# A change to a kernel

A Trainium2 kernel in raw Bass. Each change is traced through the code before it is run; then its result is given, and at the end why.

## The inputs

The reference program's inputs, by name, type and shape:

~~~text
L0_attn_x: float32 [1, 2048, 128]
L0_attn_time_decay: float32 [128, 1]
L0_attn_time_first: float32 [128, 1]
L0_attn_time_mix: float32 [1, 1, 128]
L0_attn_Wk: float32 [128, 128]
L0_attn_Wv: float32 [128, 128]
L0_attn_Wr: float32 [128, 128]
L0_attn_Wo: float32 [128, 128]
L0_ffn_Wg: float32 [128, 8]
L0_ffn_bg: float32 [8]
L0_ffn_W1: float32 [8, 128, 512]
L0_ffn_b1: float32 [8, 512]
L0_ffn_W2: float32 [8, 512, 128]
L0_ffn_b2: float32 [8, 128]
L0_ffn_Ws1: float32 [1, 128, 512]
L0_ffn_bs1: float32 [1, 512]
L0_ffn_Ws2: float32 [1, 512, 128]
L0_ffn_bs2: float32 [1, 128]
L0_c: float32 [1, 128]
L0_wmod: float32 [128, 768]
L1_attn_Wq: float32 [128, 128]
L1_attn_bq: float32 [128]
L1_attn_Wk: float32 [128, 128]
L1_attn_bk: float32 [128]
L1_attn_Wv: float32 [128, 128]
L1_attn_bv: float32 [128]
L1_ffn_router_w: float32 [8, 128]
L1_ffn_wg: float32 [8, 128, 512]
L1_ffn_wu: float32 [8, 128, 512]
L1_ffn_wd: float32 [8, 512, 128]
L1_c: float32 [1, 128]
L1_wmod: float32 [128, 768]
~~~

## The kernel

This version passes the check below. Parts that the changes do not touch are left out, as marked.

~~~python
from contextlib import ExitStack, contextmanager
import concourse.bass as bass
from concourse import mybir
F32 = mybir.dt.float32
BF16 = mybir.dt.bfloat16
I32 = mybir.dt.int32
ALU = mybir.AluOpType
ACT = mybir.ActivationFunctionType
AX = mybir.AxisListType
D = 128
NT = 2048
TB = 512
NB = NT // TB
NTILE = NT // 128
E = 8
F = 512
FC = F // 128
H = 16
DK = D // H
CAP = int(1.25 * NT / E)
LN_EPS = 1e-5
BIG = 3.0e38
# ... lines 23 to 28 left out
def blk(b, n=TB):
    return slice(b * n, (b + 1) * n)
# ... lines 31 to 54 left out
def ln_vector(dve, S, link, k, mean_ps, scale, shift):
    def center(b):
        dve.wait_ge(S.ln_mean, 4 * k + b + 1)
        dve.tensor_tensor(S.xc[:, blk(b)], S.xT[:, blk(b)], mean_ps[b % 2][:, :], ALU.subtract).then_inc(S.ln_centered, 1)
    center(0)
    center(1)
    for b in range(NB):
# ... lines 62 to 64 left out
        dve.tensor_scalar(S.hT[:, 1 + b * TB:1 + (b + 1) * TB], S.sd[:, blk(b)], shift, None, ALU.add).then_inc(S.h_ready, 1)
# ... lines 66 to 71 left out
def make_link(eng, sem):
    done = [0]
    def link(ins):
        done[0] += 1
        ins.then_inc(sem, 1)
        eng.wait_ge(sem, done[0])
    return link
def stage_mix(nc, S, A):
    with ExitStack() as ctx:
        sb = lambda n, s, d=F32: ctx.enter_context(nc.sbuf_tensor(n, s, d))
        ps = lambda n: ctx.enter_context(nc.psum_tensor(n, [128, TB], F32))
# ... lines 83 to 91 left out
        sum_kv = sb("sum_kv", [128, NT + 1])
        sum_k = sb("sum_k", [128, NT + 1])
# ... lines 94 to 100 left out
        decay, first, one_m_tm = small[:, 0:1], small[:, 1:2], small[:, 2:3]
# ... lines 102 to 109 left out
        def _(sp):
# ... lines 111 to 118 left out
        def _(pe):
            pe.wait_ge(w_in, 32)
            pe.wait_ge(silu_done, 1)
            for layer in range(2):
                for j in range(6):
                    last = pe.matmul(o_ps[:, 6 * layer + j:6 * layer + j + 1], wmod[:, layer, blk(j, 128)],
                                     silu_c[:, layer:layer + 1], start=True, stop=True)
            last.then_inc(mod_mm, 1)
            ln_tensor(pe, S, 0, mean_ps, var_ps)
            for b in range(NB + 1):
                if b < NB:
# ... lines 130 to 132 left out
                    for j, bank in enumerate((k_ps, v_ps, r_ps)):
                        pe.matmul(bank[:, :], wmix[:, j, :], xm[:, b % 2, :], start=True, stop=True).then_inc(kvr_ready, 1)
# ... lines 135 to 140 left out
        def _(act):
            act.wait_ge(S.cols_in, 16)
            act.activation(c_exp, S.cols[:, C0:C1 + 1], ACT.Exp, scale=-1.0).then_inc(c_exped, 1)
            act.activation(first, S.cols[:, TF:TF + 1], ACT.Exp).then_inc(coef, 1)
# ... lines 145 to 157 left out
        def _(dve):
# ... lines 159 to 168 left out
            link(dve.tensor_scalar(c_exp, c_exp, 1.0, None, ALU.add))
            link(dve.reciprocal(c_exp, c_exp))
            dve.tensor_tensor(silu_c, S.cols[:, C0:C1 + 1], c_exp, ALU.mult).then_inc(silu_done, 1)
            dve.tensor_scalar(one_m_tm, S.cols[:, TM:TM + 1], -1.0, 1.0, ALU.mult, ALU.add).then_inc(S.x_ready, NB)
            dve.wait_ge(S.x_ready, NB)
            dve.wait_ge(coef, 3)
            link(dve.tensor_scalar(decay_row[:, :], decay_row[:, :], decay, None, ALU.add))
# ... lines 176 to 178 left out
            for c in (CA, CB):
                link(dve.tensor_scalar(mods[:, :, c], mods[:, :, c], 1.0, None, ALU.add))
            for g in (GA, GB):
                sign, size = small[:, 8:10], small[:, 10:12]
                link(dve.tensor_scalar(sign, mods[:, :, g], 0.0, 2.0, ALU.is_ge, ALU.mult))
                link(dve.tensor_scalar(sign, sign, -1.0, None, ALU.add))
# ... lines 185 to 189 left out
            def add_to_x(b):
                dve.wait_ge(o_ready, b + 1)
                dve.scalar_tensor_tensor(S.xT[:, blk(b)], o_ps[:, :], S.mod[:, GA:GA + 1], S.xT[:, blk(b)],
                                         ALU.mult, ALU.add).then_inc(S.x_ready, 1)
            for b in range(NB):
# ... lines 195 to 197 left out
                dve.scalar_tensor_tensor(xm[:, b % 2, :], h_block(S, b), S.cols[:, TM:TM + 1], mix_t[:, :],
                                         ALU.mult, ALU.add).then_inc(xm_ready, 1)
# ... lines 200 to 208 left out
                new = slice(1 + b * TB, 1 + (b + 1) * TB)
                old = slice(b * TB, (b + 1) * TB)
                link(dve.tensor_tensor_scan(sum_k[:, new], decay_row[:, :], ke, sum_k[:, b * TB:b * TB + 1],
                                            ALU.mult, ALU.add))
                link(dve.tensor_tensor_scan(sum_kv[:, new], decay_row[:, :], kv[:, :], sum_kv[:, b * TB:b * TB + 1],
                                            ALU.mult, ALU.add))
                link(dve.scalar_tensor_tensor(wk[:, :], ke, first, sum_k[:, old], ALU.mult, ALU.add))
                link(dve.scalar_tensor_tensor(wkv[:, :], kv[:, :], first, sum_kv[:, old], ALU.mult, ALU.add))
                link(dve.tensor_scalar(wk[:, :], wk[:, :], 1e-9, None, ALU.add))
                link(dve.scalar_tensor_tensor(wk[:, :], r_exp[:, b % 2, :], 1.0, wk[:, :], ALU.add, ALU.mult))
# ... lines 219 to 224 left out
def router_tensor(pe, S, logits_ps, router_w, h_done, done):
    for t in range(NTILE):
        pe.wait_ge(S.h_ready, h_done + t // (NTILE // NB) + 1)
        last = pe.matmul(logits_ps[:, blk(t, E)], h_tile(S, t), router_w, start=True, stop=True)
    last.then_inc(done, 1)
def top2_vector(dve, S, link, R, to_exp, exped):
    wide = lambda a: a.unsqueeze(2).to_broadcast([128, NTILE, E])
    rev = S.rev.unsqueeze(1).to_broadcast([128, NTILE, E])
    link(dve.tensor_reduce(R.m[:, :], R.p[:, :, :], AX.X, ALU.max))
    dve.tensor_tensor(R.p[:, :, :], R.p[:, :, :], wide(R.m[:, :]), ALU.subtract).then_inc(to_exp, 1)
    dve.wait_ge(exped, 1)
    link(dve.tensor_reduce(R.m[:, :], R.p[:, :, :], AX.X, ALU.add))
    link(dve.reciprocal(R.m[:, :], R.m[:, :]))
    link(dve.tensor_tensor(R.p[:, :, :], R.p[:, :, :], wide(R.m[:, :]), ALU.mult))
    def pick(src, top, hot):
        link(dve.tensor_reduce(top, src, AX.X, ALU.max))
        link(dve.tensor_tensor(hot, src, wide(top), ALU.is_equal))
        link(dve.tensor_tensor(hot, hot, rev, ALU.mult))
        link(dve.tensor_reduce(R.m[:, :], hot, AX.X, ALU.max))
        link(dve.tensor_tensor(hot, hot, wide(R.m[:, :]), ALU.is_equal))
    pick(R.p[:, :, :], R.top1[:, :], R.sel[:, :, :])
    link(dve.scalar_tensor_tensor(R.rest[:, :, :], R.sel[:, :, :], -2.0, R.p[:, :, :], ALU.mult, ALU.add))
    pick(R.rest[:, :, :], R.top2[:, :], R.hot[:, :, :])
    link(dve.tensor_tensor(R.sel[:, :, :], R.sel[:, :, :], R.hot[:, :, :], ALU.add))
class Routing:
    def __init__(self, sb, k):
        self.p = sb(f"rt{k}_p", [128, NTILE, E])
        self.sel = sb(f"rt{k}_sel", [128, NTILE, E])
        self.hot = sb(f"rt{k}_hot", [128, NTILE, E])
        self.rest = sb(f"rt{k}_rest", [128, NTILE, E])
        self.gate = sb(f"rt{k}_gate", [128, E, NTILE])
        self.m = sb(f"rt{k}_m", [128, NTILE])
        self.top1 = sb(f"rt{k}_top1", [128, NTILE])
        self.top2 = sb(f"rt{k}_top2", [128, NTILE])
def stage_gelu_moe(nc, S, A):
    NE = E + 1
    gates_d = A["gates0"]
    with ExitStack() as ctx:
        sb = lambda n, s, d=F32: ctx.enter_context(nc.sbuf_tensor(n, s, d))
        ps = lambda n: ctx.enter_context(nc.psum_tensor(n, [128, TB], F32))
# ... lines 265 to 268 left out
        ones_rows = sb("ones_rows", [NTILE, 128])
        gT = sb("gT", [NE, NT])
# ... lines 271 to 274 left out
        gB = [sb(f"gB_{p}", [128, NT]) for p in range(2)]
# ... lines 276 to 280 left out
        logits_ps = y_ps[0][:, 0:NTILE * E]
# ... lines 282 to 293 left out
        def _(sp):
# ... lines 295 to 297 left out
            def load_weights(e, p):
                sp.dma_start(w1[p][:, :], A["w1_0"][bass.ds(e, 1), :, :].rearrange("e p f -> (e p) f")).then_inc(w_in[p], 16)
                sp.dma_start(w2[p][:, :, :], A["w2_0"][bass.ds(e, 1), :, :].rearrange("e p (c d) -> (e p) c d", c=FC)).then_inc(w_in[p], 16)
                sp.dma_start(b1[p][:, :], A["b1_0"][bass.ds(e, 1), :, :].rearrange("e p f -> (e p) f")).then_inc(w_in[p], 16)
            def load_gate(e, p):
                sp.dma_start(gB[p][:, :], gates_d[bass.ds(e, 1), :].to_broadcast([128, NT])).then_inc(w_in[p], 16)
# ... lines 304 to 316 left out
            with sp.Fori(2, E, 2) as e:
# ... lines 318 to 321 left out
        def _(pe):
# ... lines 323 to 349 left out
            with pe.Fori(0, E // 2) as i:
# ... lines 351 to 354 left out
        def _(act):
# ... lines 356 to 365 left out
            with act.Fori(0, E // 2) as i:
# ... lines 367 to 370 left out
        def _(dve):
# ... lines 372 to 380 left out
            link(dve.tensor_tensor(R.p[:, :, :], logits_ps.rearrange("p (t e) -> p t e", e=E),
                                   bgB[:, :].unsqueeze(1).to_broadcast([128, NTILE, E]), ALU.add))
# ... lines 383 to 394 left out
            with dve.Fori(0, E // 2) as i:
# ... lines 396 to 399 left out
            for b in range(NB):
                dve.scalar_tensor_tensor(S.xT[:, blk(b)], y_ps[b][:, :], S.mod[:, GB:GB + 1], S.xT[:, blk(b)],
                                         ALU.mult, ALU.add).then_inc(S.x_ready, 1)
# ... lines 403 to 405 left out
KP = DK * len(Q_PARTS)
KM = KP + 3
VW = DK + 1
def stage_qkv(nc, S, A):
    with ExitStack() as ctx:
        sb = lambda n, s, d=F32: ctx.enter_context(nc.sbuf_tensor(n, s, d))
        ps = lambda n: ctx.enter_context(nc.psum_tensor(n, [128, TB], F32))
# ... lines 413 to 415 left out
        parts = sb("parts_sb", [128, 2, 3, TB], BF16)
        mean_ps = [ps("mean3a"), ps("mean3b")]
        var_ps = [ps("var3a"), ps("var3b")]
        qk_ps = [ps("qk0"), ps("qk1")]
        v_ps = [ps("v0"), ps("v1")]
        sem = S.sem
        w_in, qk_mm, full_done, part1, rest_done, part2, part3 = (
            sem("w_in3"), sem("qk_mm"), sem("full_done"), sem("part1"), sem("rest_done"), sem("part2"), sem("part3"))
        parts_out = [sem("q_parts_out"), sem("k_parts_out")]
        v_mm, v_done, tdone = sem("v_mm"), sem("v_done"), sem("tdone3")
        block = ctx.enter_context(nc.Block())
        @block.sync
        def _(sp):
            sp.dma_start(wqkv[:, :, :], A["wqkv"]).then_inc(w_in, 16)
            sp.dma_start(bvB[:, :], A["bv"].to_broadcast([128, D])).then_inc(w_in, 16)
            sp.dma_start(S.kop[KP:KM, :, :], A["one_rows"]).then_inc(S.ones_in, 16)
            for n in range(2 * NB):
                sp.wait_ge(part3, n + 1)
                sp.dma_start(A["qk_parts"][n % 2].rearrange("s p t -> p s t")[:, :, blk(n // 2)],
                             parts[:, n % 2, :, :]).then_inc(parts_out[n % 2], 16)
            for q_or_k in parts_out:
                sp.wait_ge(q_or_k, 16 * NB)
            for rest, heads in enumerate((slice(0, QUAD), slice(QUAD, H))):
                for j, (op, which) in enumerate(((S.qop, Q_PARTS), (S.kop, K_PARTS))):
                    for r, s in enumerate(which):
                        sp.dma_start(op[DK * r:DK * (r + 1), heads, :],
                                     A["qk_parts"][j, s].rearrange("(h d) t -> d h t", d=DK)[:, heads, :]).then_inc(S.ops_in[rest], 16)
        @block.tensor
        def _(pe):
            ln_tensor(pe, S, 2, mean_ps, var_ps)
            pe.wait_ge(w_in, 32)
            for b in range(NB):
                pe.wait_ge(S.h_ready, 2 * NB + b + 1)
                for j in range(2):
                    n = 2 * b + j
                    if n >= 2:
                        pe.wait_ge(full_done, n - 1)
                    pe.matmul(qk_ps[j][:, :], wqkv[:, j, :], h_block(S, b), start=True, stop=True).then_inc(qk_mm, 1)
                if b >= 2:
                    pe.wait_ge(v_done, b - 1)
                for u in range(TB // 128):
                    last = pe.matmul(v_ps[b % 2][:, blk(u, 128)], h_tile(S, 4 * b + u), wqkv[:, 2, :], start=True, stop=True)
                last.then_inc(v_mm, 1)
        @block.scalar
        def _(act):
            ln_scalar(act, S, 2, var_ps)
            for n in range(2 * NB):
                act.wait_ge(full_done, n + 1)
                if n >= 2:
                    act.wait_ge(parts_out[n % 2], 16 * (n // 2))
                act.activation(parts[:, n % 2, 0, :], full[:, n % 2, :], ACT.Copy).then_inc(part1, 1)
                act.wait_ge(rest_done, n + 1)
                act.activation(parts[:, n % 2, 1, :], full[:, n % 2, :], ACT.Copy).then_inc(part2, 1)
        @block.vector
        def _(dve):
            link = make_link(dve, tdone)
            link(dve.memset(S.v_all[:, :, :, DK:VW], 1.0))
            ln_vector(dve, S, link, 2, mean_ps, S.mod[:, 6 + CA:7 + CA], S.mod[:, 6 + SA:7 + SA])
            dve.wait_ge(w_in, 32)
            for b in range(NB):
                for j in range(2):
                    n = 2 * b + j
                    dve.wait_ge(qk_mm, n + 1)
                    if n >= 2:
                        dve.wait_ge(part3, n - 1)
                    x = full[:, n % 2, :]
                    dve.tensor_scalar(x, qk_ps[j][:, :], S.cols[:, BQ + j:BQ + j + 1], None, ALU.add).then_inc(full_done, 1)
                dve.wait_ge(v_mm, b + 1)
                dve.tensor_tensor(S.v_all[:, 4 * b:4 * b + 4, :, 0:DK],
                                  v_ps[b % 2][:, :].rearrange("p (t h d) -> p t h d", t=4, d=DK),
                                  bvB[:, :].rearrange("p (h d) -> p h d", d=DK).unsqueeze(1).to_broadcast([128, 4, H, DK]),
                                  ALU.add).then_inc(v_done, 1)
                for j in range(2):
                    n = 2 * b + j
                    x = full[:, n % 2, :]
                    dve.wait_ge(part1, n + 1)
                    dve.tensor_tensor(x, x, parts[:, n % 2, 0, :], ALU.subtract).then_inc(rest_done, 1)
                for j in range(2):
                    n = 2 * b + j
                    dve.wait_ge(part2, n + 1)
# ... lines 496 to 524 stand in the diff
def stage_attention(nc, S, A):
    with ExitStack() as ctx:
        sb = lambda n, s, d=F32: ctx.enter_context(nc.sbuf_tensor(n, s, d))
        ps = lambda n, w=TB: ctx.enter_context(nc.psum_tensor(n, [128, w], F32))
        mask, masked = S.sd[:, 0:MW], (S.sd[:, MW:2 * MW], S.xc[:, MW:2 * MW])
        o_sb = S.xc[:, 0:2 * TB].rearrange("p (a t) -> p a t", a=2)
        chunk_max = sb("chunk_max", [128, QUAD, NTILE, 2])
        causal_t = sb("causal_t", [128, 2, 128], BF16)
        neg_max = sb("neg_max", [128, QUAD, 4])
        max_rest = sb("max_rest", [QUAD * 4, 128])
        max_parts = sb("max_parts", [QUAD * 4, 2, 3, 128], BF16)
        probs = sb("probs", [128, 2, QUAD, TB])
        v_quad = sb("v_quad", [128, NTILE, QUAD, VW])
        max_ps = [ps("max0", MW), ps("max1", MW)]
        st_ps = [ps(f"st{n}") for n in range(3)]
        o_ps = ps("o_acc")
        qop = S.qop[:, :, :].rearrange("p h t -> p (h t)")
        kop = S.kop[:, :, :].rearrange("p h t -> p (h t)")
        sem = S.sem
        mask_in, causal_in = sem("mask_in"), sem("causal_in")
        scores_ready = sem("scores_ready")
        max_bank_free = sem("max_bank_free")
        max_stored, neg_max_ready, max_parts_ready = sem("max_stored"), sem("neg_max"), sem("max_parts")
        max_rows_in = [sem("max_rows_in0"), sem("max_rows_in1")]
        st_ready = sem("st_ready")
        st_free = sem("st_free")
        probs_free = sem("probs_free")
        v_ready, o_out = sem("v_ready"), [sem("o_out0"), sem("o_out1")]
        o_free = sem("o_free")
        block = ctx.enter_context(nc.Block())
        last_step = [max(s for s, x in enumerate(STEPS) if x[0] == g) for g in range(NB)]
        plan = chunks_by_step()
        @block.sync
        def _(sp):
            sp.dma_start(mask, A["causal"]).then_inc(mask_in, 16)
            sp.dma_start(causal_t[:, :, :], A["causal_t"]).then_inc(causal_in, 16)
            def max_rows(i, g):
                sp.wait_ge(max_parts_ready, NB * i + g + 1)
                rows = A["max_rows"][g, :, bass.ds(QUAD * i, QUAD), :]
                sp.dma_start(rows.rearrange("s j (t q) -> (j t) s q", q=128),
                             max_parts[:, g % 2, :, :]).then_inc(max_stored, 16)
                sp.wait_ge(max_stored, i * (16 * NB) + 16 * (g + 1))
                sp.dma_start(S.qop[KP:KM, bass.ds(QUAD * i, QUAD), blk(g)], rows).then_inc(max_rows_in[g % 2], 16)
            def store(i, g):
                sp.wait_ge(o_free, NB * i + g + 2)
# ... lines 570 to 583 stand in the diff
        def _(pe):
            pe.wait_ge(S.ones_in, 16)
            pe.wait_ge(causal_in, 16)
            pe.wait_ge(S.const_in, 32)
            @contextmanager
            def quad_offset(i, s):
                if isinstance(i, int):
                    yield i * (QUAD * NT)
                    return
                reg = pe.alloc_register(f"quad_offset{s}")
                pe.reg_mov(reg, i * (QUAD * NT))
                yield pe.snap(reg, min_val=0, max_val=(NQ - 2) * QUAD * NT)
                pe.free_register(reg)
# ... lines 597 to 634 stand in the diff
                for j in range(QUAD):
                    last = pe.matmul(o_ps[32 * j:32 * j + VW, off:TB], v_quad[:, kt, j, :], probs[:, s % 2, j, off:TB],
# ... lines 637 to 654 stand in the diff
            quad(NQ - 1, False)
        @block.vector
        def _(dve):
            dve.memset(chunk_max[:, :, :, :], -BIG).then_inc(max_bank_free, 2)
            dve.memset(v_quad[:, 0, 0, 0:1], 0.0).then_inc(st_free, 3)
            dve.memset(o_ps[:, :], 0.0).then_inc(o_free, 1)
            dve.memset(v_quad[:, 0, 0, 1:2], 0.0).then_inc(probs_free, 2)
# ... lines 662 to 700 stand in the diff
        @block.scalar
        def _(act):
            def quad(i, first):
                for s, (g, kt, off) in enumerate(STEPS):
                    act.wait_ge(probs_free, NS * i + s + 1)
                    for j in range(QUAD):
                        n = QUAD * s + j
                        act.wait_ge(st_ready, i * (QUAD * NS) + n + 1)
                        act.activation(probs[:, s % 2, j, off:TB], st_ps[n % 3][:, off:TB], ACT.Exp,
                                       scale=DK ** -0.5).then_inc(st_free, 1)
                    if kt == 0 and g:
                        copy_sums(i, g - 1, first)
                copy_sums(i, NB - 1, first)
            def copy_sums(i, g, first):
                act.wait_ge(probs_free, NS * i + last_step[g] + 3)
                if not (first and g < 2):
                    act.wait_ge(o_out[g % 2], i * (32 * NB) + 64 * (g // 2))
                act.activation(o_sb[:, g % 2, :], o_ps[:, :], ACT.Copy).then_inc(o_free, 1)
            quad(0, True)
            with act.Fori(1, NQ) as i:
# ... lines 721 to 731 stand in the diff
        num = sb("num", [128, NT])
        den = sb("den", [128, NT])
        sums_in = [S.sem(f"sums_in{b}") for b in range(NB)]
        tdone = S.sem("tdone5a")
        block = ctx.enter_context(nc.Block())
        @block.sync
        def _(sp):
            for b in range(NB):
                sp.dma_start(num[:, blk(b)], A["attn_sums"][:, 0:DK, blk(b)]).then_inc(sums_in[b], 16)
                sp.dma_start(den[:, blk(b)], A["attn_sums"][:, DK:VW, blk(b)].to_broadcast([H, DK, TB])).then_inc(sums_in[b], 16)
        @block.vector
        def _(dve):
            link = make_link(dve, tdone)
            for b in range(NB):
                dve.wait_ge(sums_in[b], 32)
                link(dve.reciprocal(den[:, blk(b)], den[:, blk(b)]))
                link(dve.scalar_tensor_tensor(num[:, blk(b)], num[:, blk(b)], S.mod[:, 6 + GA:7 + GA], den[:, blk(b)],
                                              ALU.mult, ALU.mult))
                dve.tensor_tensor(S.xT[:, blk(b)], S.xT[:, blk(b)], num[:, blk(b)], ALU.add).then_inc(S.x_ready, 1)
            dve.wait_ge(S.x_ready, 4 * NB)
def stage_swiglu_moe(nc, S, A):
    gates_d = A["gates1"]
    with ExitStack() as ctx:
        sb = lambda n, s, d=F32: ctx.enter_context(nc.sbuf_tensor(n, s, d))
        ps = lambda n: ctx.enter_context(nc.psum_tensor(n, [128, TB], F32))
        R = Routing(sb, 1)
        wr = sb("wr1", [128, E])
        w_t = sb("w_t", [128, 128])
        hit = sb("hit", [128, 128])
        tie = sb("tie", [128, 128])
        rank = sb("rank", [128, 128])
        count = sb("count", [128, 1])
        need = sb("need", [128, 1])
        bit = sb("bit", [128, 1], I32)
        thr = sb("thr", [128, 1], I32)
        cand = sb("cand", [128, 1], I32)
        gate_rows = sb("gate_rows1", [128, 128])
        wg = [sb(f"wgt_{p}", [128, F]) for p in range(2)]
        wu = [sb(f"wup_{p}", [128, F]) for p in range(2)]
        wd = [sb(f"wdn_{p}", [128, FC, D]) for p in range(2)]
        gB = [sb(f"gB1_{p}", [128, NT]) for p in range(2)]
        act_g = sb("act_g", [128, 2, TB])
        mul_u = sb("mul_u", [128, 2, TB])
        gated = sb("gated1", [128, 2 * FC, TB])
        y_ps = [ps(f"y1_{b}") for b in range(NB)]
        g_ps = [ps("g_ps0"), ps("g_ps1")]
        u_ps = [ps("u_ps0"), ps("u_ps1")]
        mean_ps, var_ps = g_ps, u_ps
        logits_ps = y_ps[0][:, 0:NTILE * E]
        turn_ps = y_ps[1][:, 0:128]
        total_ps = y_ps[2]
        sem = S.sem
        rw_in, logits_done, to_exp, exped = sem("rw_in1"), sem("logits1"), sem("to_exp1"), sem("exped1")
        weights_ready, turned, rows_ready, rows_out = sem("weights1"), sem("turned1"), sem("grow1"), sem("grow_out1")
        counted, totalled = sem("counted"), sem("totalled")
        w_in = [sem(f"w_in1_{p}") for p in range(2)]
        up_ready, silu_done = sem("up_ready"), sem("silu_done1")
        up_free = sem("up_free")
        gate_done = sem("gated1_done")
        gated_used = sem("used1")
        tdone, tloop, y_zero = sem("tdone6"), sem("bit_steps"), sem("y_zero")
        stored = sem("stored")
        block = ctx.enter_context(nc.Block())
        @block.sync
        def _(sp):
            sp.dma_start(wr[:, :], A["wr1"]).then_inc(rw_in, 16)
            def load_weights(e, p):
                sp.dma_start(wg[p][:, :], A["wg_1"][bass.ds(e, 1), :, :].rearrange("e p f -> (e p) f")).then_inc(w_in[p], 16)
                sp.dma_start(wu[p][:, :], A["wu_1"][bass.ds(e, 1), :, :].rearrange("e p f -> (e p) f")).then_inc(w_in[p], 16)
                sp.dma_start(wd[p][:, :, :], A["wd_1"][bass.ds(e, 1), :, :].rearrange("e p (c d) -> (e p) c d", c=FC)).then_inc(w_in[p], 16)
            def load_gate(e, p):
                sp.dma_start(gB[p][:, :], gates_d[bass.ds(e, 1), :].to_broadcast([128, NT])).then_inc(w_in[p], 16)
            load_weights(0, 0)
            load_weights(1, 1)
            sp.wait_ge(rows_ready, 1)
            sp.dma_start(gates_d.rearrange("e (c j) -> (e c) j", j=128), gate_rows[:, :]).then_inc(rows_out, 16)
            sp.wait_ge(rows_out, 16)
            load_gate(0, 0)
            load_gate(1, 1)
            with sp.Fori(1, E // 2) as i:
# ... lines 812 to 820 left out
        def _(pe):
# ... lines 822 to 825 left out
            pe.transpose(turn_ps, R.gate[:, :, :].rearrange("p e c -> p (e c)"), S.ident).then_inc(turned, 1)
            def total(n, weights=None):
                pe.wait_ge(counted, n)
                pe.matmul(total_ps[:, 0:1], S.same_expert if weights is None else weights, count[:, :],
                          start=True, stop=True).then_inc(totalled, 1)
            total(1)
            with pe.Fori(2, NBITS + 1) as n:
                total(n)
            total(NBITS + 1)
            total(NBITS + 2, S.earlier_tile)
# ... lines 836 to 850 left out
            with pe.Fori(0, E // 2) as i:
# ... lines 852 to 859 left out
        def _(act):
# ... lines 861 to 863 left out
            with act.Fori(0, E) as e:
# ... lines 865 to 869 left out
        def _(dve):
# ... lines 871 to 878 left out
            link(dve.tensor_tensor(R.m[:, :], R.top1[:, :], R.top2[:, :], ALU.add))
            link(dve.tensor_scalar(R.m[:, :], R.m[:, :], 1e-6, None, ALU.add))
            link(dve.reciprocal(R.m[:, :], R.m[:, :]))
            link(dve.tensor_tensor(R.p[:, :, :], R.p[:, :, :], R.m[:, :].unsqueeze(2).to_broadcast([128, NTILE, E]), ALU.mult))
            link(dve.tensor_tensor(R.p[:, :, :], R.p[:, :, :], R.sel[:, :, :], ALU.mult))
            link(dve.tensor_scalar(R.sel[:, :, :], R.sel[:, :, :], -1.0, None, ALU.add))
            dve.tensor_tensor(R.gate[:, :, :].rearrange("p e c -> p c e"), R.p[:, :, :], R.sel[:, :, :],
                              ALU.add).then_inc(weights_ready, 1)
            dve.wait_ge(turned, 1)
# ... lines 888 to 890 left out
            def count_from(n):
                dve.tensor_scalar(hit[:, :], w_t[:, :], cand[:, :].bitcast(F32), None, ALU.is_ge, ALU.add,
# ... lines 893 to 901 left out
            with dve.Fori(0, NBITS) as k:
                count_from(k + 1)
                settle(k * 3, S.consts[:, bass.ds(k + 392, 1)], S.bits[:, bass.ds(k + 1, 1)])
            link(dve.tensor_scalar(hit[:, :], w_t[:, :], thr[:, :].bitcast(F32), None, ALU.is_gt))
            dve.tensor_scalar(tie[:, :], hit[:, :], 1.0, None, ALU.mult, ALU.add, accum_out=count[:, :]).then_inc(counted, 1)
            dve.wait_ge(totalled, NBITS + 1)
            link(dve.tensor_scalar(need[:, :], total_ps[:, 0:1], -1.0, float(CAP), ALU.mult, ALU.add))
            link(dve.tensor_scalar(tie[:, :], w_t[:, :], thr[:, :].bitcast(F32), None, ALU.is_equal))
            link(dve.tensor_tensor_scan(rank[:, :], tie[:, :], tie[:, :], 0.0, ALU.add, ALU.max))
            dve.tensor_copy(count[:, :], rank[:, 127:128]).then_inc(counted, 1)
            dve.wait_ge(totalled, NBITS + 2)
            link(dve.tensor_tensor(need[:, :], need[:, :], total_ps[:, 0:1], ALU.subtract))
            link(dve.tensor_scalar(rank[:, :], rank[:, :], need[:, :], None, ALU.is_le))
            link(dve.tensor_tensor(tie[:, :], tie[:, :], rank[:, :], ALU.mult))
            link(dve.tensor_tensor(hit[:, :], hit[:, :], tie[:, :], ALU.add))
# ... lines 917 to 919 left out
            with dve.Fori(0, E // 2) as i:
                for p in range(2):
                    dve.wait_ge(w_in[p], i * 64 + 64)
                    for n in range(4 * FC):
                        at = 16 * p + n
                        dve.wait_ge(silu_done, i * 32 + (at + 1))
                        dve.tensor_tensor(mul_u[:, n % 2, :], act_g[:, n % 2, :], u_ps[n % 2][:, :], ALU.mult).then_inc(up_free, 1)
                        dve.wait_ge(up_free, i * 32 + (at + 3))
                        dve.wait_ge(gated_used, i * 32 + (at + 1))
# ... lines 929 to 931 left out
            for b in range(NB):
                dve.scalar_tensor_tensor(S.xT[:, blk(b)], y_ps[b][:, :], S.mod[:, 6 + GB:7 + GB], S.xT[:, blk(b)],
                                         ALU.mult, ALU.add).then_inc(S.x_ready, 1)
def stage_store(nc, S, A):
    with ExitStack() as ctx:
# ... lines 937 to 939 left out
        def _(sp):
# ... lines 941 to 943 left out
def build(nc, A):
    with ExitStack() as ctx:
        S = Shared()
        sb = lambda n, s, d=F32: ctx.enter_context(nc.sbuf_tensor(n, s, d))
        S.sem = lambda n: ctx.enter_context(nc.semaphore(n))
        S.xT = sb("xT_s", [128, NT])
        S.hT = sb("hT_s", [128, NT + 1])
        S.xc = sb("xc_s", [128, NT])
        S.sd = sb("sd_s", [128, NT])
        S.sq = sb("sq_s", [128, 2, TB])
        S.cols = sb("cols_s", [128, 7])
        S.mod = sb("mod_s", [128, 12])
        S.eps_col = sb("eps_col", [128, 1])
        S.mean_w = sb("mean_w", [128, 128])
        S.consts = sb("consts_s", [128, A["consts"].shape[1]])
        S.ident = S.consts[:, 0:128]
        S.same_expert = S.consts[:, 128:256]
        S.earlier_tile = S.consts[:, 256:384]
        S.rev = S.consts[:, 384:392]
        S.bits = sb("bits", [128, NBITS + 1], I32)
        S.cols_in, S.const_in, S.ones_in, S.eps_set = S.sem("cols_in"), S.sem("const_in"), S.sem("ones_in"), S.sem("eps_set")
        S.x_ready, S.h_ready = S.sem("x_ready"), S.sem("h_ready")
        S.ln_mean, S.ln_centered, S.ln_squared = S.sem("ln_mean"), S.sem("ln_centered"), S.sem("ln_squared")
        S.ln_var, S.ln_sd = S.sem("ln_var"), S.sem("ln_sd")
        S.x_in = [S.sem(f"x_in{b}") for b in range(NB)]
# ... lines 969 to 971 left out
        if STAGE >= 4:
            with ExitStack() as ctx34:
                sb34 = lambda n, s, d=F32: ctx34.enter_context(nc.sbuf_tensor(n, s, d))
                S.qop = sb34("qop", [KM, H, NT], BF16)
                S.kop = sb34("kop", [KM, H, NT], BF16)
                S.v_all = sb34("v_all", [128, NTILE, H, VW])
                S.ops_in, S.split = [S.sem("ops_in0"), S.sem("ops_in1")], S.sem("max_split")
# ... lines 979 to 985 left out
def kernel(**inputs):
# ... lines 987 to 996 left out
    causal[:, 896:] = np.where(part[None, :] > part[:, None], -BIG, 0.0)
# ... lines 998 to 1027 left out
    A = {n: nc.dram_tensor(f"in_{n}", a.shape, F32, kind="ExternalInput").ap() for n, a in arrays.items()}
    one_rows = np.ones((3, H, NT), ml_dtypes.bfloat16)
    arrays["one_rows"] = one_rows
    arrays["bits"] = cc(np.broadcast_to(np.append(1 << np.arange(NBITS - 1, -1, -1), 0).astype(np.int32), (128, NBITS + 1)))
    A["bits"] = nc.dram_tensor("in_bits", (128, NBITS + 1), I32, kind="ExternalInput").ap()
    arrays["causal_t"] = cc(np.stack([np.eye(128), np.where(part[None, :] < part[:, None], -BIG, 0.0)], axis=1)
                            .astype(ml_dtypes.bfloat16))
    A["causal_t"] = nc.dram_tensor("in_causal_t", (128, 2, 128), BF16, kind="ExternalInput").ap()
    A["one_rows"] = nc.dram_tensor("in_one_rows", one_rows.shape, BF16, kind="ExternalInput").ap()
    A["gates0"] = nc.dram_tensor("gates0", (E + 1, NT), F32, kind="Internal").ap()
    A["qk_parts"] = nc.dram_tensor("qk_parts", (2, 3, D, NT), BF16, kind="Internal").ap()
    A["max_rows"] = nc.dram_tensor("max_rows", (NB, 3, H, TB), BF16, kind="Internal").ap()
    A["attn_sums"] = nc.dram_tensor("attn_sums", (H, VW, NT), F32, kind="Internal").ap()
    A["gates1"] = nc.dram_tensor("gates1", (E, NT), F32, kind="Internal").ap()
    A["out"] = nc.dram_tensor("out", (D, NT), F32, kind="ExternalOutput").ap()
    build(nc, A)
    r = _run(nc, [{f"in_{n}": a for n, a in arrays.items()}], core_ids=[0])
    return cc(r.results[0]["out"].T).reshape(1, NT, D)
~~~

## The check

Each version is built for the chip and then run in the instruction-level simulator with its race detector on. The run must end, and the outputs must be finite and agree with the reference within bounds. A version can fail by a data race, a semaphore race, a deadlock, NaN or inf, wrong values, a read of memory that it has not written, or a refusal by the build. The simulator fills memory that was never written with NaN and refuses most reads of bytes that still belong to an earlier tile.

## Change 1, to the kernel above

~~~diff
--- before.py
+++ after.py
@@ -496,29 +496,37 @@
                     dve.tensor_tensor(parts[:, n % 2, 2, :], full[:, n % 2, :], parts[:, n % 2, 1, :],
                                       ALU.subtract).then_inc(part3, 1)
 QUAD = 4
+LEAD_16THS = 8.5
 NQ = H // QUAD
 MW = 2 * TB
 STEPS = [(g, kt, max(0, kt - 4 * g) * 128) for g in range(NB) for kt in range(4 * g + 4)]
+TURN_DELAY = 3
 CHUNKS = []
 for _g in range(NB):
-    for _t in range(4 * _g, 4 * _g + 4):
-        for _j in range(QUAD):
-            for _c in range(_t * 128 // MW + 1):
-                CHUNKS.append((_t, _j, _c, min(MW, 128 * (_t + 1) - MW * _c)))
-    CHUNKS.append(None)
+    _block = [("chunk", _t, _j, _c, min(MW, 128 * (_t + 1) - MW * _c))
+              for _t in range(4 * _g, 4 * _g + 4) for _j in range(QUAD) for _c in range(_t * 128 // MW + 1)]
+    CHUNKS += _block if _g == 0 else _block[:TURN_DELAY] + [("turn", _g - 1)] + _block[TURN_DELAY:]
+CHUNKS.append(("turn", NB - 1))
+BLOCK_LAST = [max(n for n, c in enumerate(CHUNKS) if c[0] == "chunk" and c[1] // 4 == g) for g in range(NB)]
 NS, NCH = len(STEPS), len(CHUNKS)
+CHUNK_COST = [c[4] if c[0] == "chunk" else 64 for c in CHUNKS]
+CHUNK_COST[-1] = 2 * MW
+LEAD = next(n for n in range(NCH) if 16 * sum(CHUNK_COST[:n]) >= LEAD_16THS * sum(CHUNK_COST))
 def chunks_by_step():
+    order = [(n, 0) for n in range(LEAD, NCH)] + [(n, 1) for n in range(LEAD)]
     step_cost = [TB - off for _, _, off in STEPS]
-    chunk_cost = [c[3] if c else 16 for c in CHUNKS]
+    total = sum(CHUNK_COST)
     done, at, spent, out = 0, 0, 0, []
     for cost in step_cost:
         done += cost
-        while at < NCH and spent * sum(step_cost) <= done * sum(chunk_cost):
-            spent += chunk_cost[at]
+        first = at
+        while at < NCH and (spent + CHUNK_COST[order[at][0]] // 2) * sum(step_cost) <= done * total:
+            spent += CHUNK_COST[order[at][0]]
             at += 1
-        out.append(at)
-    out[-1] = NCH
+        out.append(order[first:at])
+    out[-1] += order[at:]
     return out
+V_FIRST = 12
 def early(eng, value):
     if not isinstance(value, int):
         eng.compute_val(value)
@@ -570,14 +578,23 @@
                 for j in range(QUAD):
                     sp.dma_start(A["attn_sums"][bass.ds(QUAD * i + j, 1), :, blk(g)].rearrange("o v t -> (o v) t"),
                                  o_sb[32 * j:32 * j + VW, g % 2, :]).then_inc(o_out[g % 2], 16)
-            for g in range(NB):
-                max_rows(0, g)
+            max_rows(0, 0)
+            max_rows(0, 1)
             with sp.Fori(0, NQ - 1) as i:
-                for g in range(NB):
-                    max_rows(i + 1, g)
-                    store(i, g)
-            for g in range(NB):
-                store(NQ - 1, g)
+                max_rows(i, 2)
+                store(i, 0)
+                store(i, 1)
+                max_rows(i, 3)
+                max_rows(i + 1, 0)
+                store(i, 2)
+                max_rows(i + 1, 1)
+                store(i, 3)
+            max_rows(NQ - 1, 2)
+            store(NQ - 1, 0)
+            store(NQ - 1, 1)
+            max_rows(NQ - 1, 3)
+            store(NQ - 1, 2)
+            store(NQ - 1, 3)
             for half in o_out:
                 sp.wait_ge(half, 8 * QUAD * NB * NQ)
         @block.tensor
@@ -597,38 +614,39 @@
             def chunk(at, i, ahead, n):
                 pe.wait_ge(max_bank_free, i * NCH + (ahead * NCH + n + 1))
                 bank = max_ps[n % 2]
-                if CHUNKS[n] is None:
-                    g = sum(c is None for c in CHUNKS[:n])
+                if CHUNKS[n][0] == "turn":
+                    g = CHUNKS[n][1]
                     pe.wait_ge(neg_max_ready, i * NB + (ahead * NB + g + 1))
                     pe.transpose(bank[0:4 * QUAD, 0:128], neg_max[:, :, :].rearrange("p j t -> p (j t)"),
                                  S.ident).then_inc(scores_ready, 1)
                     return
-                t, j, c, width = CHUNKS[n]
+                _, t, j, c, width = CHUNKS[n]
                 head = (ahead * QUAD + j) * NT
                 for u in range(0, width, TB):
                     w = min(TB, width - u)
                     last = pe.matmul(bank[:, u:u + w], qop[0:KP, bass.ds(at + (head + 128 * t), 128)],
                                      kop[0:KP, bass.ds(at + (head + MW * c + u), w)], start=True, stop=True)
                 last.then_inc(scores_ready, 1)
-            def scores(at, i, s):
+            def scores(at, i, s, j):
                 g, kt, off = STEPS[s]
-                if kt == 0:
+                if kt == 0 and j == 0:
                     pe.wait_ge(max_rows_in[g % 2], i * (8 * NB) + 16 * (g // 2 + 1))
-                for j in range(QUAD):
-                    n = QUAD * s + j
-                    pe.wait_ge(st_free, i * (QUAD * NS) + max(n + 1, 3))
-                    own = kt >= 4 * g
-                    last = pe.matmul(st_ps[n % 3][:, off:TB], kop[0:KM, bass.ds(at + (j * NT + 128 * kt), 128)],
-                                     qop[0:KM, bass.ds(at + (j * NT + TB * g + off), TB - off)],
-                                     start=True, stop=not own)
-                    if own:
-                        last = pe.matmul(st_ps[n % 3][:, off:off + 128], causal_t[:, 0, :], causal_t[:, 1, :],
-                                         start=False, stop=True)
-                    last.then_inc(st_ready, 1)
+                n = QUAD * s + j
+                pe.wait_ge(st_free, i * (QUAD * NS) + max(n + 1, 3))
+                own = kt >= 4 * g
+                last = pe.matmul(st_ps[n % 3][:, off:TB], kop[0:KM, bass.ds(at + (j * NT + 128 * kt), 128)],
+                                 qop[0:KM, bass.ds(at + (j * NT + TB * g + off), TB - off)],
+                                 start=True, stop=not own)
+                if own:
+                    last = pe.matmul(st_ps[n % 3][:, off:off + 128], causal_t[:, 0, :], causal_t[:, 1, :],
+                                     start=False, stop=True)
+                last.then_inc(st_ready, 1)
             def products(i, s):
                 g, kt, off = STEPS[s]
                 if s == 0:
-                    pe.wait_ge(v_ready, i + 1)
+                    pe.wait_ge(v_ready, 2 * i + 1)
+                if kt == V_FIRST and g == NB - 1:
+                    pe.wait_ge(v_ready, 2 * i + 2)
                 if kt == 0:
                     pe.wait_ge(o_free, NB * i + g + 1)
                 pe.wait_ge(st_free, i * (QUAD * NS) + QUAD * (s + 1) + 3)
@@ -637,18 +655,19 @@
                                      start=(kt == 0), stop=(kt == 4 * g + 3))
                 last.then_inc(probs_free, 1)
             pe.wait_ge(S.ops_in[0], 12 * 16)
-            for n in range(NCH):
+            for n in range(LEAD):
                 chunk(0, 0, 0, n)
             pe.wait_ge(S.ops_in[1], 12 * 16)
-            def quad(i, beside):
+            def quad(i, next_too):
                 for s in range(NS):
+                    beside = [c for c in plan[s] if next_too or not c[1]]
                     with quad_offset(i, s) as at:
-                        scores(at, i, s)
-                        if beside:
-                            for n in range(plan[s - 1] if s else 0, plan[s]):
-                                chunk(at, i, 1, n)
-                    if s:
-                        products(i, s - 1)
+                        for j in range(QUAD):
+                            scores(at, i, s, j)
+                            for n, ahead in beside[j * len(beside) // QUAD:(j + 1) * len(beside) // QUAD]:
+                                chunk(at, i, ahead, n)
+                            if j == 2 and s:
+                                products(i, s - 1)
                 products(i, NS - 1)
             with pe.Fori(0, NQ - 1) as i:
                 quad(i, True)
@@ -662,39 +681,41 @@
             dve.wait_ge(max_bank_free, 2)
             def maxima(i, first):
                 for n, c in enumerate(CHUNKS):
-                    if c:
-                        early(dve, NCH * i + n + 1)
-                        dve.wait_ge(mask_in, 16)
-                        dve.wait_ge(scores_ready, NCH * i + n + 1)
+                    if c[0] == "turn":
+                        split_maxima(i, first, n, c[1])
+                        continue
+                    early(dve, NCH * i + n + 1)
+                    dve.wait_ge(mask_in, 16)
+                    dve.wait_ge(scores_ready, NCH * i + n + 1)
                     bank = max_ps[n % 2]
-                    if c:
-                        t, j, k, width = c
-                        out = chunk_max[:, j, t, k:k + 1]
-                        if MW * k + width == 128 * (t + 1):
-                            dve.tensor_tensor_reduce(masked[n % 2][:, 0:width], bank[:, 0:width], mask[:, MW - width:MW], 1.0,
-                                                     -BIG, ALU.add, ALU.max, out).then_inc(max_bank_free, 1)
-                        else:
-                            dve.tensor_reduce(out, bank[:, 0:width], AX.X, ALU.max).then_inc(max_bank_free, 1)
-                        continue
-                    g = sum(x is None for x in CHUNKS[:n])
-                    dve.wait_ge(max_bank_free, NCH * i + n + 2)
-                    dve.tensor_reduce(neg_max[:, :, :], chunk_max[:, :, 4 * g:4 * g + 4, :], AX.X, ALU.max,
-                                      negate=True).then_inc(neg_max_ready, 1)
-                    dve.wait_ge(scores_ready, NCH * i + n + 1)
-                    if not (first and g < 2):
-                        dve.wait_ge(max_rows_in[g % 2], i * (8 * NB) + 16 * (g // 2))
-                    parts = max_parts[:, g % 2, :, :]
-                    turned = bank[0:4 * QUAD, 0:128]
-                    dve.tensor_copy(parts[:, 0, :], turned).then_inc(S.split, 1)
-                    dve.wait_ge(S.split, i * (2 * NB) + 2 * g + 1)
-                    dve.tensor_tensor(max_rest[:, :], turned, parts[:, 0, :], ALU.subtract).then_inc(max_bank_free, 1)
-                    dve.wait_ge(max_bank_free, NCH * i + n + 3)
-                    dve.tensor_copy(parts[:, 1, :], max_rest[:, :]).then_inc(S.split, 1)
-                    dve.wait_ge(S.split, i * (2 * NB) + 2 * g + 2)
-                    dve.tensor_tensor(parts[:, 2, :], max_rest[:, :], parts[:, 1, :], ALU.subtract).then_inc(max_parts_ready, 1)
-                    early(dve, NB * i + g + 1)
-                    dve.wait_ge(mask_in, 16)
-                    dve.wait_ge(max_parts_ready, NB * i + g + 1)
+                    _, t, j, k, width = c
+                    out = chunk_max[:, j, t, k:k + 1]
+                    if MW * k + width == 128 * (t + 1):
+                        dve.tensor_tensor_reduce(masked[n % 2][:, 0:width], bank[:, 0:width], mask[:, MW - width:MW], 1.0,
+                                                 -BIG, ALU.add, ALU.max, out).then_inc(max_bank_free, 1)
+                    else:
+                        dve.tensor_reduce(out, bank[:, 0:width], AX.X, ALU.max).then_inc(max_bank_free, 1)
+                    if n in BLOCK_LAST:
+                        g = BLOCK_LAST.index(n)
+                        dve.wait_ge(max_bank_free, NCH * i + n + 3)
+                        dve.tensor_reduce(neg_max[:, :, :], chunk_max[:, :, 4 * g:4 * g + 4, :], AX.X, ALU.max,
+                                          negate=True).then_inc(neg_max_ready, 1)
+            def split_maxima(i, first, n, g):
+                dve.wait_ge(scores_ready, NCH * i + n + 1)
+                if not (first and g < 2):
+                    dve.wait_ge(max_rows_in[g % 2], i * (8 * NB) + 16 * (g // 2))
+                parts = max_parts[:, g % 2, :, :]
+                turned = max_ps[n % 2][0:4 * QUAD, 0:128]
+                dve.tensor_copy(parts[:, 0, :], turned).then_inc(S.split, 1)
+                dve.wait_ge(S.split, i * (2 * NB) + 2 * g + 1)
+                dve.tensor_tensor(max_rest[:, :], turned, parts[:, 0, :], ALU.subtract).then_inc(max_bank_free, 1)
+                dve.wait_ge(max_bank_free, NCH * i + n + 3)
+                dve.tensor_copy(parts[:, 1, :], max_rest[:, :]).then_inc(S.split, 1)
+                dve.wait_ge(S.split, i * (2 * NB) + 2 * g + 2)
+                dve.tensor_tensor(parts[:, 2, :], max_rest[:, :], parts[:, 1, :], ALU.subtract).then_inc(max_parts_ready, 1)
+                early(dve, NB * i + g + 1)
+                dve.wait_ge(mask_in, 16)
+                dve.wait_ge(max_parts_ready, NB * i + g + 1)
             maxima(0, True)
             with dve.Fori(1, NQ) as i:
                 maxima(i, False)
@@ -721,11 +742,16 @@
                 quad(i, False)
         @block.gpsimd
         def _(pool):
-            def quad(i):
+            def gather(i, tiles):
+                pool.tensor_copy(v_quad[:, tiles, :, :], S.v_all[:, tiles, bass.ds(QUAD * i, QUAD), :]).then_inc(v_ready, 1)
+            first, rest = slice(0, V_FIRST), slice(V_FIRST, NTILE)
+            gather(0, first)
+            gather(0, rest)
+            with pool.Fori(1, NQ) as i:
+                pool.wait_ge(probs_free, NS * i + (V_FIRST - NTILE + 2))
+                gather(i, first)
                 pool.wait_ge(probs_free, NS * i + 2)
-                pool.tensor_copy(v_quad[:, :, :, :], S.v_all[:, :, bass.ds(QUAD * i, QUAD), :]).then_inc(v_ready, 1)
-            with pool.Fori(0, NQ) as i:
-                quad(i)
+                gather(i, rest)
 def stage_attention_out(nc, S, A):
     with ExitStack() as ctx:
         sb = lambda n, s, d=F32: ctx.enter_context(nc.sbuf_tensor(n, s, d))
~~~

### Trace

1. The hunks, in order.
 - Constants: `CHUNKS` gets tagged tuples. Each turn moves `TURN_DELAY` = 3 chunks into the next block. `BLOCK_LAST`, `CHUNK_COST` and `LEAD` are new, and `chunks_by_step` returns lists of `(n, ahead)`.
 - Sync queue: reorders `max_rows` and `store` (`max_stored`, `max_rows_in`, `o_free`, `o_out`).
 - Tensor queue: `chunk` reads tags, `scores` takes one head, and `products` waits on `v_ready` at `2 * i + 1` and `2 * i + 2`.
 - Tensor `quad`: only `LEAD` chunks come before the loop; the rest are interleaved by head, with `products` after head 2.
 - Vector queue: `neg_max` is made at a block's last chunk; `split_maxima` runs at the turn (`max_ps`, `max_rest`, `max_parts`).
 - Pool queue: `v_quad` is gathered in two parts, tiles 0:12 and 12:16. The first quad's gathers stand before the loop, with no wait.

2. Constants. The blocks hold 16, 16, 32 and 32 chunks, so with 4 turns NCH = 100 and NS = 40. The turns sit at n = 19, 36, 69 and 99; `BLOCK_LAST` = [15, 32, 65, 98]. Widths sum to 5120 + 13312 + 21504 + 29696 = 69632. Turns add 3·64 + 2048, for a total of 71872. The 8.5/16 mark is 38182; the sum of the first 63 is 38016 and of the first 64 is 38528, so LEAD = 64. Turns 0 and 1 of quad 0 therefore precede the loop. PE order is 0..63, then 64..99 of quad 0 followed by 0..63 of quad 1, and so on, the same as the order of `maxima` on the vector engine. The last quad filters out `ahead` = 1, so nothing is issued beyond quad 3.

3. Does a turn come before the scores that need it? Step costs sum to 17408, a ratio of about 4.13. Turn 2 (n = 69) comes after about 4288 of cost, at step 2, before step 12 where g = 2 starts. Turn 3 (n = 99) needs 31296 + 1024 ≤ 4.13·done, so done ≥ 7828, which is step 18, before step 24. Turn 0 of the next quad falls at step 22. Closed by these numbers.

4. Bank and maxima counts. PE chunk n waits `max_bank_free` ≥ n + 1, which is 2 plus the releases of chunks 0..n-2. Each chunk releases once; each turn releases once, at the `max_rest` subtract. At n = 15 the vector engine waits `NCH * i + n + 3` = 18 = 2 + 16, so all of block 0's `chunk_max` has landed before `neg_max` reads it. Turn 19 waits `neg_max_ready` ≥ 1. The next `neg_max` write is after n = 32, past `split_maxima` at 19, which waited `scores_ready` ≥ 20, so the transpose has read the old values. `max_rest` is guarded by `max_bank_free` ≥ n + 3 before its read and by the final `max_parts_ready` wait before reuse. This closes.

5. Can the sync queue's new order lock up? `max_rows` still runs in (i, g) order, so `max_stored` at `i * 64 + 16 * (g + 1)` is right. `store(i, 0)` needs `copy_sums(i, 0)` near step 4, and `store(i, 1)` needs the one at step 12, which needs `max_rows(i, 2)`, issued earlier. `max_rows(i, 3)` follows and is needed only at step 24. `max_rows(i + 1, 0)` needs the turn of step 22; `store(i, 2)` needs step 24; `max_rows(i + 1, 1)` needs a turn inside quad i; `store(i, 3)` needs the end of quad i. The vector engine's waits on `max_rows_in` (for g = 3, `32 * i + 16`) name transfers issued earlier. No cycle. Two transfers on one `max_rows_in` do not overlap, because the next split waits for the previous 16.

6. PE against ScalarE. `scores(s, 2)` needs st_free = 4s + 3, so all exps of step s-1, which need products through s-3. `scores(s, 3)` needs the exp of (s, 0), which needs products through s-2, issued in step s-1 at j = 2. `products(s-1)` waits for exps of step s-1. At a block start, `products` waits on `o_free` from `copy_sums`, which follows the previous step's exps and waits for products already issued. This closes.

7. `v_quad` in the loop. For i ≥ 1 the first gather waits `NS * i + (V_FIRST - NTILE + 2)`, that is 40i - 2: the initial 2 plus 40i - 4 products, so through step 35 of the previous quad. Steps 36..39 read tiles 12..15 only, so tiles 0..11 are free. The rest waits 40i + 2, all products. PE waits `2i + 1` before step 0 and `2i + 2` before tile 12 in g = 3; smaller g never reaches tile 12. The loop part holds.

8. `v_quad` before the loop. The old code had `pool.wait_ge(probs_free, NS * i + 2)` for i = 0 too, a wait for `probs_free` ≥ 2. Those two counts come from `dve.memset(v_quad[:, 0, 0, 1:2], 0.0).then_inc(probs_free, 2)`. The vector engine also issues `dve.memset(v_quad[:, 0, 0, 0:1], 0.0).then_inc(st_free, 3)`. Both lines stand outside the diff's hunks, so they remain. Does anything now order them with `gather(0, first)`?

9. `gather(0, first)` is `pool.tensor_copy(v_quad[:, 0:12, :, :], S.v_all[...])`. It covers tile 0, head 0, elements 0 and 1 on all 128 partitions, exactly the two memset columns. The pool body begins with `gather(0, first)`, and no wait stands before it. The vector body begins with `chunk_max`, then the `v_quad` and `o_ps` memsets, and none waits for `v_ready`. The Trainium skill's architecture page says engines run their own streams and synchronize only through semaphores, and that unsynced concurrent access to one memory is a hazard. Both come after the previous stage, but nothing at the opening orders them against each other.

10. Could PE's waits order them afterwards? PE waits both `v_ready` and `st_free` before `products`, which orders both writers before the reader, not with each other. If a memset lands last, column 0 or 1 of tile 0 for head 0 becomes zero, giving wrong sums; if the gather lands last, the values are right. Either way the write-write pair is unordered. `gather(0, rest)` touches tiles 12..15 and does not meet the memsets.

11. Weighing. The schedule, bank counts, sync order and loop gathers hold. The one fault is the dropped initial wait on `probs_free`: Pool and VectorE write `v_quad[:, 0, 0, 0:2]` with nothing between them. This is unordered on every schedule, so the race detector should meet it at the opening of the attention stage, before any wrong value could be compared. The forecast is a data race.

Verdict before the run: it fails with a data race (chance of passing: 4 in 100).

### Result

The version failed with a data race.

~~~text
RaceCondition: Single-core race (core 0)
WRITE(v_quad) without proper synchronization with prior op WRITE(v_quad) which is Pool instruction #5, but this WRITE is only synchronized with Pool instructions through #4.
Prior Instruction I-9312 :  PL TensorCopy out=[dt.float32@v_quad_set:[[576, 128], [1, 432]]] in=[dt.float32@v_all_set:[[2304, 128], [144, 12], [1, 36]]]  update:S[v_ready]++1
Current Instruction I-7222 : DVE Memset out=[dt.float32@v_quad_set:[[576, 128], [1, 1]]] mode=Const constant=0  update:S[st_free]+=3
~~~

## Trying a fix

Steps 8 to 10 found it: Pool instruction #5 is `gather(0, first)`, 12 tiles wide, and I-7222 is the `st_free` memset of column 0. The repair restores Pool's wait for `probs_free` ≥ 2, whose VectorE memset of column 1 comes last of the two.

~~~diff
--- before.py
+++ after.py
@@ -746,4 +746,5 @@
                 pool.tensor_copy(v_quad[:, tiles, :, :], S.v_all[:, tiles, bass.ds(QUAD * i, QUAD), :]).then_inc(v_ready, 1)
             first, rest = slice(0, V_FIRST), slice(V_FIRST, NTILE)
+            pool.wait_ge(probs_free, 2)
             gather(0, first)
             gather(0, rest)
~~~

Both `v_quad` memsets now precede the first gather, as they did in the passing kernel. The memsets wait for nothing from Pool, so no cycle arises. The first `probs_free` count from PE follows `v_ready` ≥ 1 and hence this wait, so no uncounted increment races it. The remaining risk is a second fault in the reordered schedule, above all its loop waits or turn timing; the counts in steps 2 to 7 hold on recount. Chance of passing: 90 in 100.

The patched version passed the check.

The pass confirms that `pool.wait_ge(probs_free, 2)` orders both memsets before the first gather; nothing was run on a chip. The patch cures the fault and leaves the new schedule whole. It gives up overlap at the opening: both gathers also wait behind the `chunk_max` and `o_ps` memsets, which Pool never touches. Raising both counts by writes to a buffer that VectorE alone uses would also remove this fault.

## Why change 1 failed

The rule is from the Trainium skill's architecture page: engines synchronize only through semaphores, and unsynced concurrent access to one memory is a hazard. Before the change, Pool's wait for `NS * i + 2` protected the two memsets at i = 0, since VectorE issues them in order on its FIFO queue and the later one supplies the 2.

A chip could be harmed (not run): a memset landing last would zero element 0 or 1 of tile 0, head 0, in `v_quad` on all 128 partitions.

The trace in hindsight. The forecast was right. Steps 8 to 10 decided it: the dropped `probs_free` ≥ 2, then the overlap of `gather(0, first)` with the two memset columns, then the absence of any wait between the writers.

Step 1 is false in "Each turn moves `TURN_DELAY` = 3 chunks into the next block": three of the four do, while `("turn", NB - 1)` is appended at the end, at n = 99, as step 2 itself counts.

Step 9's "Both come after the previous stage" rests on builder behaviour that is not printed. The patched version passes with the same schedule, which supports the closings of steps 3 to 7 in the simulator.

To carry over. When a wait is dropped from the first trip of a loop, find which instructions supplied its initial count. Then see whether they, or instructions issued before them on the same queue, touch the buffer of the now unguarded access, with a write on at least one side. Here the reported memset raises `st_free`, and the old wait covered it only because it comes before the memset that raises `probs_free`. A dummy memset used to raise a semaphore is a real write.
